# A change to a kernel

A Trainium2 kernel in raw Bass. Each change is traced through the code before it is run; then its result is given, and at the end why.

## The inputs

From the reference program:

~~~python
kernel_name = 'mk_xattn_ffn_d2_seqx_r4_0e161b'
~~~

The reference program's inputs, by name, type and shape:

~~~text
x: float32 [16, 128, 256]
ctx_1024: float32 [16, 128, 256]
mask_Bx1x1xS2_ik0: int32 [16, 1, 1, 128]
L0_xattn_Wq: float32 [256, 256]
L0_xattn_bq: float32 [256]
L0_xattn_Wk: float32 [256, 256]
L0_xattn_bk: float32 [256]
L0_xattn_Wv: float32 [256, 256]
L0_xattn_bv: float32 [256]
L0_xattn_gamma: float32 [256]
L0_xattn_beta: float32 [256]
L0_ffn_Wr: float32 [8, 256]
L0_ffn_br: float32 [8]
L0_ffn_Wl1: float32 [8, 256, 1024]
L0_ffn_bl1: float32 [8, 1024]
L0_ffn_Wl2: float32 [8, 512, 256]
L0_ffn_bl2: float32 [8, 256]
L0_ffn_biases_N: float32 [8]
L1_xattn_Wq: float32 [256, 1024]
L1_xattn_Wk: float32 [256, 1024]
L1_xattn_Wv: float32 [256, 1024]
L1_xattn_Wk_ip: float32 [256, 1024]
L1_xattn_Wv_ip: float32 [256, 1024]
L1_xattn_Wk_ap: float32 [256, 1024]
L1_xattn_Wv_ap: float32 [256, 1024]
L1_xattn_Wo: float32 [1024, 256]
L1_xattn_bo: float32 [256]
L1_xattn_rel_k: float32 [33, 64]
L1_xattn_rel_v: float32 [33, 64]
L1_xattn_alpha: float32 []
L1_xattn_beta: float32 []
L1_ffn_w1: float32 [1024, 256]
L1_ffn_conv_w: float32 [1024, 1, 3]
L1_ffn_conv_b: float32 [1024]
L1_ffn_w2: float32 [256, 1024]
~~~

## The kernel

This version passes the check below. Parts that the changes do not touch are left out, as marked.

~~~python
from contextlib import ExitStack
import itertools
import numpy as np
import concourse.bass as bass
from concourse import mybir
F32 = mybir.dt.float32
BF16 = mybir.dt.bfloat16
I32 = mybir.dt.int32
U32 = mybir.dt.uint32
ALU = mybir.AluOpType
ACT = mybir.ActivationFunctionType
X = mybir.AxisListType.X
P = 128
NB = 16
D = 256
KD = D // P
NH = 16
DH0 = D // NH
STRIP = 32
HPT = P // STRIP
MT0 = NH // HPT
SCALE0 = 1.0 / DH0 ** 0.5
MASKED_PARTS = (-998244352.0, -1753088.0, -2560.0)
assert sum(MASKED_PARTS) == -1.0e9
EPS0 = 1e-6
EPS = 1e-5
# ... lines 27 to 32 stand in the diff
KH = HE // P
ROWS_E = NB * P + P
N_TILES = (NB * P * TOPK + NE * (P - 1)) // P
class Link:
    def __init__(self, eng, sem, per):
        self.eng, self.sem, self.per, self.n, self.base = eng, sem, per, 0, 0
    def begin(self, b):
        self.base, self.n = b * self.per, 0
    def add(self, ins):
        ins.then_inc(self.sem, 1)
        self.n += 1
        assert self.n <= self.per, self.n
        return self.base + self.n
    def wait(self, count):
        apart(self.eng, self.sem, count)
    def __call__(self, ins):
        self.wait(self.add(ins))
    def end(self):
        assert self.n == self.per, (self.n, self.per)
def since(eng, sem, count):
    if isinstance(count, int) and count <= 0:
        return
    eng.wait_ge(sem, count)
def apart(eng, sem, count):
    if not isinstance(count, int):
        count = eng.to_reg(count)
        eng.wait_ge(sem, 1)
    since(eng, sem, count)
def constants():
    c = {}
    c["ident"] = np.eye(P, dtype=np.float32)
    c["before"] = np.triu(np.ones((P, P), np.float32), 1)
    c["ones"] = np.ones((P, P), np.float32)
    c["halves"] = np.concatenate([np.eye(P // 2, dtype=np.float32)] * 2)
    row = np.arange(P)
    c["side"] = np.stack([row % STRIP // DH0 == u for u in range(2)], axis=1).astype(np.float32)
    parts = np.zeros((P, 1), np.float32)
    for n, part in enumerate(MASKED_PARTS):
        parts[n::STRIP] = part
    c["masked"] = parts
    e = np.arange(NE, dtype=np.float32)
    c["expert"] = np.tile(e, (P, 1))
# ... lines 75 to 78 left out
    i, j = np.arange(P)[:, None], np.arange(TEXT)[None, :]
    c["behind_band"] = (j - i >= MAXREL).astype(np.float32)
# ... lines 81 to 88 left out
def layer0(nc, t, shared):
    with ExitStack() as ctx:
# ... lines 91 to 104 left out
        def sem(name):
            shared["semaphores"].append(nc.alloc_semaphore(name=name))
            return shared["semaphores"][-1]
# ... lines 108 to 111 left out
        ident, before, ones = cst("ident"), cst("before"), cst("ones")
# ... lines 113 to 138 left out
        qT = sb("a_qT", [P, KD, P])
        kT = sb("a_kT", [P, KD, 2, P])
        va = [sb(f"a_va{p}", [P, NH, STRIP]) for p in range(2)]
        soft = [[sb(f"a_soft{p}{h}", [P, HPT // 2, MT0, P]) for h in range(2)] for p in range(2)]
# ... lines 143 to 176 left out
        text_c = ctx.enter_context(nc.sbuf_tensor("a_text_c", [P, KD, EARLY_TILES * P], F32))
        text_v = [ctx.enter_context(nc.sbuf_tensor(f"a_text_v{k}", [P, 512], F32)) for k in range(TEXT_BANKS)]
        S = [ps(f"a_S{j}", [P, MT0, P]) for j in range(HPT)]
# ... lines 180 to 239 left out
        def text_part(n):
            k, at, w = n % TEXT_BANKS, n // 2 * P, n % 2 * 512
            return k, t["values"][0][at:at + P, w:w + 512], text_v[k][:, :], S[k][:, :, :].rearrange("p m n -> p (m n)")
# ... lines 243 to 247 left out
        def _(sp):
# ... lines 249 to 272 left out
            def steps(b, i, p):
# ... lines 274 to 283 left out
                if isinstance(b, int) and b == NB - 4:
                    sp.dma_start(text_w[:, :, :], t["L1_Wv0"].rearrange("(k p) n -> p k n", p=P)).then_inc(s_text, 16)
                    sp.dma_start(text_c[:, :, :], t["text_ctxT"].rearrange("p (c n) -> p c n", c=KD)[:, :, 0:EARLY_TILES * P])\
# ... lines 287 to 354 left out
        def _(act):
# ... lines 356 to 366 left out
            def queries(b, p):
                act.wait_ge(g["q_mm"], b + 1)
                since(act, g["s_mm"], b)
                for m in range(KD):
                    ins = nc.scalar.activation(qT[:, m, :], M[0][:, m * P:(m + 1) * P], ACT.Identity,
                                               bias=bqs[:, m:m + 1], scale=SCALE0)
# ... lines 373 to 378 left out
            def exps(b, p, h):
                act.wait_ge(g["s_max"], 2 * b + h + 1)
                since(act, g["p_mm"], 4 * (b - 1))
                for u in range(HPT // 2):
                    j = h * (HPT // 2) + u
                    for m in range(MT0):
                        ins = nc.scalar.activation(soft[p][h][:, u, m, :], S[j][:, m, :], ACT.Exp, bias=top[:, j, m:m + 1])
# ... lines 386 to 398 left out
            def exp_scores(b):
                act.wait_ge(g["score"], b + 1)
                nc.scalar.activation(escore[:, bass.ds(b, 1), :].rearrange("p o e -> p (o e)"), score[:, :], ACT.Exp,
                                     bias=negmax[:, 0:1]).then_inc(g["esc"], 1)
            def text_values(halves):
                for n in halves:
                    k, _, rows, bank = text_part(n)
                    act.wait_ge(text_mm, n + 1)
                    since(act, shared["s_text_out"][k], 16 * (n // TEXT_BANKS))
                    nc.scalar.activation(rows, bank, ACT.Copy).then_inc(text_sb, 1)
# ... lines 409 to 443 left out
        def _(pe):
# ... lines 445 to 472 left out
            def scores(b, p):
                strip = [slice(j * STRIP, (j + 1) * STRIP) for j in range(HPT)]
# ... lines 475 to 481 left out
                for c in range(KD):
                    for j, r in enumerate(strip):
                        ins = nc.tensor.matmul(S[j][:, 2 * c:2 * c + 2, :], qT[r, c, :], kT[r, c, :, :], start=False, stop=(c == KD - 1))
                ins.then_inc(g["s_mm"], 1)
            def probabilities(b, p, k):
# ... lines 487 to 493 left out
                for m in range(MT0):
                    ins = nc.tensor.transpose(M[k % 2][:, m * P:(m + 1) * P], soft[p][k // 2][:, k % 2, m, :], ident)
                ins.then_inc(g["p_mm"], 1)
            def attend(b, p):
# ... lines 498 to 500 left out
                for m in range(MT0):
                    for k in range(HPT):
                        strip, side = 2 * (m % 2) + k // 2, 2 * (m // 2) + k % 2
                        ins = nc.tensor.matmul(T[0][k * STRIP:(k + 1) * STRIP, m * P:(m + 1) * P], va[p][:, m * HPT + k, :],
                                               pT[strip][:, side, :], start=True, stop=True, tile_position=(0, k * STRIP))
# ... lines 506 to 529 left out
            def text_values(halves):
                for n in halves:
                    k, at, w = n % TEXT_BANKS, n // 2 * P, n % 2 * 512
# ... lines 533 to 536 left out
                    for c in range(KD):
                        ins = nc.tensor.matmul(S[k][:, :, :].rearrange("p m n -> p (m n)"), text_c[:, c, at:at + P], text_w[:, c, w:w + 512],
# ... lines 539 to 578 left out
        def _(dve):
# ... lines 580 to 777 left out
            for n in range(EARLY_HALVES - 4, EARLY_HALVES - 2):
                k, _, rows, bank = text_part(n)
                dve.wait_ge(text_mm, n + 1)
                dve.wait_ge(shared["s_text_out"][k], 16 * (n // TEXT_BANKS))
                nc.vector.tensor_copy(rows, bank).then_inc(text_dv, 1)
def experts(nc, t, shared):
    with ExitStack() as ctx:
# ... lines 785 to 788 left out
        def sem(name):
            shared["semaphores"].append(nc.alloc_semaphore(name=name))
            return shared["semaphores"][-1]
# ... lines 792 to 799 left out
        bias = [sb(f"b_bias{p}", [P, 2 * KH]) for p in range(2)]
# ... lines 801 to 835 left out
        def _(sp):
            def load(n, p):
                at = tile_row[0:1, n:n + 1] if isinstance(n, int) else tile_row[0:1, bass.ds(n, 1)]
                row = sp.value_load(at, min_val=0, max_val=NE * ROWS_E - P)
# ... lines 840 to 869 left out
        def _(act):
# ... lines 871 to 874 left out
            def activate(n, p):
# ... lines 876 to 878 left out
                for m in range(KH):
                    ins = nc.scalar.activation(gate[p][:, m, :], G[p][:, m, :], ACT.Silu, bias=bias[p][:, m:m + 1])
# ... lines 881 to 885 left out
            def steps(n, i, p):
# ... lines 887 to 890 left out
                if isinstance(n, int) and n == 3:
                    at = 0
                    for s, m in SHORT:
                        act.dma_start(shared["short"][:, at:at + KD * NB * m], t[f"short_ctxT{s}"]).then_inc(shared["s_short"], 16)
                        at += KD * NB * m
            by_tile(steps)(act)
        def expert_of(eng, n):
            at = tile_expert[0:1, n:n + 1] if isinstance(n, int) else tile_expert[0:1, bass.ds(n, 1)]
            return eng.value_load(at, min_val=0, max_val=NE - 1)
# ... lines 900 to 941 left out
        def _(dve):
# ... lines 943 to 959 left out
            def bias_columns(n, p, e):
                since(dve, g["silu"], n - 1)
                nc.vector.tensor_copy(bias[p][:, :], b1[:, bass.ds(e, 1), :].rearrange("p o m -> p (o m)")).then_inc(g["bias_sb"], 1)
# ... lines 963 to 970 left out
            def hidden(n, p):
# ... lines 972 to 974 left out
                for m in range(KH):
                    ins = nc.vector.scalar_tensor_tensor(hidT[p][:, m, :], U[p][:, m, :], bias[p][:, KH + m:KH + m + 1], gate[p][:, m, :],
# ... lines 977 to 1015 left out
DH1 = 64
INNER = NH * DH1
MT1 = INNER // P
NREL = 2 * MAXREL + 1
NSTEP = NREL - 1
BH = P // NSTEP
BT = NH // BH
STREAMS = [(0, TEXT), (TEXT, TEXT + IMG), (TEXT + IMG, P)]
NS = len(STREAMS)
SCALE1 = 1.0 / DH1 ** 0.5
RELW = P - 1 + TEXT
REL_LO = P - 1 - MAXREL
LAYER1_PARTS = 16
L1_EARLY = ["Wq", "Wk0", "Wk1", "Wk2", "Wv0", "Wv1"]
HS = NH // 2
MS = MT1 // 2
NPAIR = NB // 2
SHORT = [(s, z - a) for s, (a, z) in enumerate(STREAMS) if s]
NSHORT = P - TEXT
# ... lines 1035 to 1037 left out
VALUE_TILES = [(s, at, min(at + P, NB * ROWS_OF[s])) for s in range(NS) for at in range(0, NB * ROWS_OF[s], P)]
TEXT_TILES = sum(s == 0 for s, _, _ in VALUE_TILES)
FIRST_TILES = TEXT_TILES + 2
EARLY_TILES, TEXT_BANKS = 4, 4
EARLY_HALVES = 2 * EARLY_TILES
PAIR_TILES = [(m, m + 2) for m in range(0, MT1, 2)]
# ... lines 1044 to 1050 left out
TURNS_AHEAD = 2 * MT1 + 2 * AHEAD_TURNS + 2 * (len(VALUE_TILES) - EARLY_TILES) + 4
assert PAIR_TURNS % 2 == 0
class Turns:
    def __init__(self):
        self.n, self.bank = 0, 0
    @staticmethod
    def at(i, p):
        return i * PAIR_TURNS + p * EVEN_TURNS + TURNS_AHEAD - BEHIND_TURNS
    def begin(self, b, i, p):
        if not isinstance(b, int) or b == 2 * LOOP_END:
            self.n, self.bank = self.at(i, p), self.at(0, p) % 2
        else:
            assert b in (0, NB - 1) or (self.n == self.at(i, p) and self.bank == self.n % 2), (b, self.n)
    def next(self):
        n, k = self.n, self.bank
        self.n, self.bank = n + 1, 1 - k
        return n, k
class Front:
    def __init__(self, nc, t, shared, sb):
        def sem(name):
            shared["semaphores"].append(nc.alloc_semaphore(name=name))
            return shared["semaphores"][-1]
# ... lines 1073 to 1101 left out
    def normal(self, act, b, p):
        act.wait_ge(self.g["rstd"], b + 1)
        since(act, self.g["rnd"], b)
        self.nc.scalar.activation(self.xn[:, :], self.x_in[p][:, :], ACT.Identity, bias=self.rstd[:, 2:3], scale=self.rstd[:, 1:2])\
            .then_inc(self.g["xn"], 1)
    def rounded(self, act, b):
        act.wait_ge(self.g["inv1"], b + 1)
        since(act, self.g["xi"], b)
        self.nc.scalar.activation(self.rnd[:, :], self.xn[:, :], ACT.Identity, bias=self.round_up[:, 0:1], scale=self.inv1[:, 0:1])\
# ... lines 1111 to 1129 left out
def attention1(nc, t, shared):
    with ExitStack() as ctx:
# ... lines 1132 to 1135 left out
        def sem(name):
            shared["semaphores"].append(nc.alloc_semaphore(name=name))
            return shared["semaphores"][-1]
# ... lines 1139 to 1147 left out
        assert NE == MT1
# ... lines 1149 to 1151 left out
        relk = sb("c_steps_k", [P, 2 * NSTEP])
        steps_v = sb("c_steps_v", [P, DH1])
        first_row = sb("c_first_row", [P, DH1])
# ... lines 1155 to 1162 left out
        two = range(2)
# ... lines 1164 to 1173 left out
        xn = [sb(f"c_xn{p}", [P, D]) for p in two]
        xT = sb("c_xT", [P, KD, P])
        qT = [sb(f"c_qT{p}", [P, MT1, P]) for p in two]
        cT = sb("c_cT", [P, KD, 2, TEXT])
        kT = sb("c_kT", [P, MT1, 2, P])
        v = [sb(f"c_v{p}", [P, INNER]) for p in two]
        relw = [sb(f"c_relw{h}", [P, HS, RELW]) for h in two]
        bias = [sb(f"c_bias{p}", [P, NH, TEXT]) for p in two]
        soft = [sb(f"c_soft{p}", [P, NH, P]) for p in two]
        spare = shared["short"]
        short_c, at = {}, 0
        for s, n in SHORT:
            short_c[s] = spare[:, at:at + KD * NB * n].rearrange("p (c n) -> p c n", c=KD)
            at += KD * NB * n
        text_c = [a[:, :, :].rearrange("p h n -> p (h n)") for a in bias]
        value_c = {0: text_c, **{s: [short_c[s][:, c, :] for c in range(KD)] for s, _ in SHORT}}
        short_k = [[v[h][:, k * BG * NSHORT:(k + 1) * BG * NSHORT] for k in two] for h in range(NGROUP)]
        top = sb("c_top", [P, NS, NH])
        total = sb("c_total", [P, NS, NH])
        share = sb("c_share", [P, NS, NH])
        pT = [sb(f"c_pT{k}", [P, 4, P]) for k in range(4)]
        short_v = [[pT[2 * k + w][:, :, :].rearrange("p h n -> p (h n)") for w in two] for k in two]
        far = sb("c_far", [P, NH, TEXT])
        band = [sb(f"c_band{p}", [P, NH, NSTEP]) for p in two]
        bandT = sb("c_bandT", [P, BT, P])
        attT = sb("c_attT", [P, MT1, P])
        S = ps("c_S", [P, NH, P])
        T = [ps(f"c_T{k}", [P, 512]) for k in two]
        O = [ps(f"c_O{h}", [P, MS, P]) for h in two]
        rel_d = [nc.dram_tensor(f"rel_windows{p}", (P, NH, RELW), F32, kind="Internal").ap() for p in two]
        prob_d = t["prob_rows"]
        short_kd = nc.dram_tensor("short_keys", (P, MT1, NB * NSHORT), F32, kind="Internal").ap()
        value_d = t["values"]
        s_w = sem("c_weights")
        s_short = shared["s_short"]
        s_text = sem("c_text_context")
        s_kout = [[sem(f"c_short_keys_out{h}{k}") for k in two] for h in range(NGROUP)]
        s_vout = [sem(f"c_short_values_out{k}") for k in two]
        s_kin = sem("c_short_keys_in")
        s_vin = [sem(f"c_values_in{p}") for p in two]
        s_ctx = sem("c_context")
        s_late = sem("c_late_weights")
# ... lines 1216 to 1221 stand in the diff
        s_ffn = sem("c_ffn_weights")
        s_sums = sem("c_ffn_sums")
        s_total = sem("c_ffn_total")
        l_ffn = sem("cl_ffn")
        s_in = [sem(f"c_in{p}") for p in two]
        s_pick = [sem(f"c_picked{p}") for p in two]
        s_relout = [sem(f"c_relout{h}") for h in two]
        s_relin = [sem(f"c_relin{p}") for p in two]
        s_pout = [sem(f"c_pout{p}") for p in two]
        s_pin = [sem(f"c_pin{p}") for p in two]
        s_x3 = [sem(f"c_x3out{p}") for p in two]
        names = "filled emptied pick x2 var rstd xn x2b s_mm s_sub s_exp share soft tails bandv pv_mm o_mm o_sb y_mm x3"
        g = {n: sem("c_" + n) for n in names.split()}
        l_front, l_sum, l_pool = (sem("cl_" + n) for n in "front sum pool".split())
        l_softs = [sem(f"cl_soft{h}") for h in range(2)]
        W = [(relT["k"][:, :], t["L1_relk"]), (relT["v"][:, :], t["L1_relv"]),
             (steps_v[:, :], t["L1_relv_rows"]), (first_row[:, :], t["L1_relv_first"].partition_broadcast(P)), (bo[:, :], t["L1_bo"].partition_broadcast(P)),
             (alphas[:, :], t["L1_alphas"].partition_broadcast(P)),
             (taps[:, :, :], t["L1_conv_w"].rearrange("(m p) k -> p m k", p=P))]
        W_READY = 16 * len(W)
        def sheared(d, at, step, parts, width):
            part, head, _ = d.ap
            return bass.AP(d.tensor, d.offset + at, [[part[0] + step, parts], [head[0], NH], [1, width]])
        def by_batch(steps):
            def run(eng):
                for b in range(4):
                    steps(b, b // 2, b % 2, b == 0, False)
                with eng.Fori(2, LOOP_END) as i:
                    for p in range(2):
                        steps(i * 2 + p, i, p, False, False)
                for b in range(2 * LOOP_END, NB):
                    steps(b, b // 2, b % 2, False, b == NB - 1)
            return run
        def there(b):
            return not isinstance(b, int) or b < NB
        def back(b):
            return not isinstance(b, int) or b >= 0
        def rows_of(d, b):
            return d[bass.ds(b, 1)].rearrange("o p d -> (o p) d")
        block = ctx.enter_context(nc.Block())
        @block.sync
        def _(sp):
            def load(b, p):
                sp.dma_start(x_in[p][:, :], rows_of(t["x1"], b)).then_inc(s_in[p], 16)
            def load_context(b, p):
                sp.dma_start(cT[:, :, p, :], rows_of(t["ctxT"], b).rearrange("p (c n) -> p c n", c=KD)[:, :, 0:TEXT]).then_inc(s_ctx, 16)
            def load_keys(b, p):
                sp.dma_start(kT[:, :, p, TEXT:P], short_kd[:, :, bass.ds(b * NSHORT, NSHORT)]).then_inc(s_kin, 16)
            def load_values(b, p):
                for (a, z), d in zip(STREAMS, value_d):
                    sp.dma_start(v[p][a:z, :], d[bass.ds(b * (z - a), z - a)]).then_inc(s_vin[p], 16)
            def rel_in(b, i, p):
# ... lines 1274 to 1287 stand in the diff
            for p in two:
                load(p, p)
            for q in two:
                load_context(q, q)
            for dst, src in W:
                sp.dma_start(dst, src).then_inc(s_w, 16)
            for c in range(KD):
                sp.dma_start(text_c[c], t["text_ctxT"][:, c * NB * TEXT:(c + 1) * NB * TEXT]).then_inc(s_text, 16)
            sp.wait_ge(g["x2"], 1)
            load(2, 0)
            sp.wait_ge(g["emptied"], 2 * MT1)
            for name in ("Wv2", "Wo"):
                sp.dma_start(weights[name], t["L1_" + name].rearrange("(k p) n -> p k n", p=P)).then_inc(s_late, 16)
            sp.dma_start(wf[0].rearrange("p (k n) -> p k n", k=KD), t["L1_w1T"].rearrange("(k p) n -> p k n", p=P)).then_inc(s_ffn, 16)
            sp.dma_start(wf[1].rearrange("p (k n) -> p k n", k=MH), t["L1_w2T"].rearrange("(k p) n -> p k n", p=P)).then_inc(s_ffn, 16)
            for out in s_kout[0] + s_kout[1]:
# ... lines 1304 to 1309 stand in the diff
                sp.wait_ge(s_vout[k], 32 * len(VALUE_TILES[EARLY_TILES:][k::2]))
            for out in shared["s_text_out"]:
                sp.wait_ge(out, 16 * EARLY_HALVES // TEXT_BANKS)
            for q in two:
                load_values(q, q)
            apart(sp, g["filled"], TURNS_AHEAD)
            for q in two:
                load_context(2 + q, q)
            def steps(b, i, p, first, last):
                if there(b + 3):
                    apart(sp, g["x2"], b + 2)
                    load(b + 3, 1 - p)
                if p == 1 and there(b + 1):
                    apart(sp, g["s_mm"], 2 * b + 2)
                    for q in two:
                        load_keys(b + 1 + q, q)
                if not first and there(b + 1):
                    apart(sp, g["pv_mm"], 4 * b)
                    load_values(b + 1, 1 - p)
                if p == 1 and there(b + 3):
                    apart(sp, g["filled"], Turns.at(i, 1) + TO_KEYS)
                    for q in two:
                        load_context(b + 3 + q, q)
                if isinstance(b, int) and b == NB - 1:
                    for q in two:
                        sp.wait_ge(s_x3[q], 16)
                        feed.load(sp, q, q)
                prob_out(b, i, p)
                if back(b - 2):
                    store(b - 2, p)
                band_in(b, i, p)
                if there(b + 2):
                    rel_in(b + 2, i + 1, p)
            by_batch(steps)(sp)
            for p in two:
                store(NB - 2 + p, p)
            for p in two:
                sp.wait_ge(s_x3[p], 16 * (NB // 2))
        @block.gpsimd
        def _(pool):
            lk = Link(pool, l_pool, 1)
            def pick_rows(b, i, p):
                apart(pool, s_pick[p], 32 * i)
                nc.gpsimd.tensor_copy(pick[p][:, :], shared["tile_rows"][:, bass.ds(b, 1), :].rearrange("p o k -> p (o k)"))\
                    .then_inc(g["pick"], 1)
            def gather(b, p):
                apart(pool, g["x2"], b - 1)
                apart(pool, g["pick"], b + 1)
                for k in range(TOPK):
                    nc.gpsimd.indirect_dma_start(picked[p][k][:, :], None, t["expert_out"],
                                                 bass.IndirectOffsetOnAxis(pick[p][:, k:k + 1], 0)).then_inc(s_pick[p], 16)
            def inverse_std(b, p):
                apart(pool, g["var"], b + 1)
                lk.begin(b)
                lk(nc.gpsimd.tensor_scalar(rstd[p][:, 0:1], agg[p][:, 1:2], EPS, None, ALU.add))
                nc.gpsimd.tensor_tensor(rstd[p][:, 1:2], rstd[p][:, 0:1], shared["mhalf"][:, :], ALU.pow).then_inc(g["rstd"], 1)
            def residual(b, p):
                pool.wait_ge(g["x2"], b + 1)
                since(pool, g["x3"], b - 1)
                nc.gpsimd.tensor_tensor(x2b[p][:, :], x2[p][:, :], bo[:, :], ALU.add).then_inc(g["x2b"], 1)
            def normalise(b, p, h):
                hs = slice(h * HS, (h + 1) * HS)
                pool.wait_ge(g["share"], 2 * b + h + 1)
                for s, (a, z) in enumerate(STREAMS):
                    ins = nc.gpsimd.tensor_tensor(soft[p][:, hs, a:z], soft[p][:, hs, a:z],
                                                  share[:, s, hs].unsqueeze(2).to_broadcast([P, HS, z - a]), ALU.mult)
                ins.then_inc(g["soft"], 1)
            def tails(b, p):
                pool.wait_ge(g["soft"], 2 * b + 2)
                since(pool, g["bandv"], b)
                nc.gpsimd.tensor_tensor(far[:, :, :], soft[p][:, :, 0:TEXT],
                                        cst("behind_band").unsqueeze(1).to_broadcast([P, NH, TEXT]), ALU.mult).then_inc(g["tails"], 1)
            nc.gpsimd.memset(feed.round_up[:, :], ROUND).then_inc(feed.s_round, 1)
            for p in two:
                pick_rows(p, 0, p)
                gather(p, p)
            for h in two:
                nc.gpsimd.memset(relw[h][:, :, 0:REL_LO + 1], 0.0).then_inc(s_clear, 1)
            nc.gpsimd.memset(relk[:, :], 0.0).then_inc(s_clear, 1)
            inverse_std(0, 0)
            pick_rows(2, 1, 0)
            gather(2, 0)
            inverse_std(1, 1)
            pool.wait_ge(s_w, W_READY)
# ... lines 1394 to 1399 stand in the diff
                if there(b + 2):
                    inverse_std(b + 2, p)
                if there(b + 3):
                    pick_rows(b + 3, i + 1 + p, 1 - p)
                    gather(b + 3, 1 - p)
                for h in range(2):
                    normalise(b, p, h)
                tails(b, p)
            by_batch(steps)(pool)
            for q in two:
                feed.inverse_std(pool, q)
            feed.whole_rows(pool, 0, 0)
        @block.scalar
        def _(act):
            turns = Turns()
            def empty(dst, view, **kw):
                n, k = turns.next()
                act.wait_ge(g["filled"], n + 1)
                nc.scalar.activation(dst, view(T[k]), ACT.Copy, **kw).then_inc(g["emptied"], 1)
            def parts(m):
                return lambda bank: bank[:, :].rearrange("p (m n) -> p m n", m=m)
            def projected(dst, tiles):
                for a, z in tiles:
                    n = 2 * (z - a)
                    empty(dst[:, a:z, :, 0:TEXT].rearrange("p m q n -> p (m q) n"),
                          lambda bank: bank[:, 0:n * TEXT].rearrange("p (m n) -> p m n", m=n))
            def queries(p, halves):
                for u in halves:
                    empty(qT[p][:, u * MS:(u + 1) * MS, :], parts(MS), scale=SCALE1)
            def short_keys():
                def step(u, first):
                    for k in two:
                        m = u * 2 + k
                        for h in range(NGROUP):
                            turns.n = m * NGROUP + h
                            if not first:
                                act.wait_ge(s_kout[h][k], 16 * u)
                            empty(short_k[h][k], lambda bank: bank[:, 0:BG * NSHORT])
                        for h in range(NGROUP):
                            apart(act, g["emptied"], m * NGROUP + h + 1)
                            act.dma_start(short_kd[:, bass.ds(m, 1), h * BG * NSHORT:(h + 1) * BG * NSHORT].rearrange("p o n -> p (o n)"),
                                          short_k[h][k]).then_inc(s_kout[h][k], 16)
                step(0, True)
                with act.Fori(1, MT1 // 2) as u:
                    step(u, False)
                turns.n = NGROUP * MT1
            def values(tiles):
                for k in tiles:
                    s, a, z = VALUE_TILES[k]
                    since(act, s_vout[k % 2], 32 * ((k - EARLY_TILES) // 2))
                    for w in two:
                        empty(short_v[k % 2][w][0:z - a, :], lambda bank: bank[0:z - a, :])
                        act.wait_ge(g["emptied"], turns.n)
                        act.dma_start(value_d[s][a:z, w * 512:(w + 1) * 512], short_v[k % 2][w][0:z - a, :]).then_inc(s_vout[k % 2], 16)
            def rows():
                empty(xT[:, :, :], lambda bank: bank[:, 0:D].rearrange("p (c n) -> p c n", c=KD))
            def windows(b, i, p, halves, at):
                lo, hi = REL_LO + 1, REL_LO + NREL
                for h in halves:
                    n, k = turns.next()
                    act.wait_ge(g["filled"], n + 1)
                    since(act, s_relout[h], 16 * b)
                    r, w = T[k][:, 0:HS * NSTEP].rearrange("p (h r) -> p h r", h=HS), relw[h]
                    nc.scalar.activation(w[:, :, lo:hi], r, ACT.Copy)
                    nc.scalar.activation(w[:, :, hi:RELW], r[:, :, NSTEP - 1:NSTEP].to_broadcast([P, HS, RELW - hi]), ACT.Copy)\
# ... lines 1465 to 1471 stand in the diff
                nc.scalar.activation(soft[p][:, hs, :], soft[p][:, hs, :], ACT.Exp).then_inc(g["s_exp"], 1)
            def bands():
                empty(bandT[:, :, :], parts(BT))
            def attended(b):
                since(act, g["y_mm"], b)
                for h in two:
                    act.wait_ge(g["o_mm"], 2 * b + h + 1)
                    nc.scalar.activation(attT[:, h * MS:(h + 1) * MS, :], O[h][:, :, :], ACT.Copy).then_inc(g["o_sb"], 1)
            def probs(k):
                empty(pT[k][:, :, :], parts(4))
            short_keys()
            values(range(EARLY_TILES, TEXT_TILES))
            act.wait_ge(s_clear, 3)
            act.wait_ge(s_w, W_READY)
            nc.scalar.activation(tanhs[:, :], alphas[:, :], ACT.Tanh).then_inc(s_setup, 1)
            for q in two:
                rows()
                values((TEXT_TILES + q,))
                queries(q, two)
                windows(q, 0, q, two, 0)
            projected(kT, PAIR_TILES)
            values(range(FIRST_TILES, FIRST_TILES + 2))
            exps(0, 0, 0)
            values(range(FIRST_TILES + 2, FIRST_TILES + 4))
            exps(0, 0, 1)
            values(range(FIRST_TILES + 4, len(VALUE_TILES)))
            assert turns.n == TURNS_AHEAD
            for out in s_kout[0] + s_kout[1]:
                act.wait_ge(out, 16 * (MT1 // 2))
            def behind():
                for k in range(4):
                    probs(k)
            def steps(b, i, p, first, last):
                turns.begin(b, i, p)
                if isinstance(b, int) and b == 1:
                    for k in two:
                        act.wait_ge(s_vout[k], 32 * len(VALUE_TILES[EARLY_TILES:][k::2]))
                if not first:
                    behind()
                if there(b + 2):
                    rows()
                if not first:
# ... lines 1514 to 1542 left out
        def _(pe):
# ... lines 1544 to 1551 left out
            def transposes(parts):
                n, bank = turn()
                for j, part in enumerate(parts):
                    ins = nc.tensor.transpose(bank[0:part.shape[1], j * P:(j + 1) * P], part, ident)
                ins.then_inc(g["filled"], 1)
                return n
            def short_keys():
                for m in range(MT1):
                    for h in range(NGROUP):
                        _, bank = turn()
                        dst = bank[:, 0:BG * NSHORT].rearrange("p (b n) -> p b n", b=BG)
                        for s, n in SHORT:
                            a, z = (e - TEXT for e in STREAMS[s])
                            for c in range(KD):
                                ins = nc.tensor.matmul(dst[:, :, a:z], wk[s][:, c, m * P:(m + 1) * P],
                                                       short_c[s][:, c, h * BG * n:(h + 1) * BG * n].rearrange("p (b n) -> p b n", b=BG),
                                                       start=(c == 0), stop=(c == KD - 1))
                        ins.then_inc(g["filled"], 1)
            def values(tiles):
                for s, a, z in tiles:
                    for w in two:
                        n, bank = turn()
                        for c in range(KD):
                            ins = nc.tensor.matmul(bank[0:z - a, :], value_c[s][c][:, a:z], wv[s][:, c, w * 512:(w + 1) * 512],
                                                   start=(c == 0), stop=(c == KD - 1))
                        ins.then_inc(g["filled"], 1)
            def rows(b, p):
                pe.wait_ge(g["xn"], b + 1)
                return transposes([xn[p][:, c * P:(c + 1) * P] for c in range(KD)])
            def projected(weight):
                for first_tile, end in PAIR_TILES:
                    n, bank = turn()
                    dst = bank[:, 0:(end - first_tile) * 2 * TEXT].rearrange("p (m q n) -> p m q n", q=2, n=TEXT)
                    for m in range(first_tile, end):
                        for c in range(KD):
                            ins = nc.tensor.matmul(dst[:, m - first_tile, :, :], weight[:, c, m * P:(m + 1) * P], cT[:, c, :, :],
                                                   start=(c == 0), stop=(c == KD - 1))
                    ins.then_inc(g["filled"], 1)
            def queries(n_rows):
                taken(n_rows)
                for u in two:
                    n, bank = turn()
                    for j in range(MS):
                        m = u * MS + j
                        for c in range(KD):
                            ins = nc.tensor.matmul(bank[:, j * P:(j + 1) * P], wq[:, c, m * P:(m + 1) * P], xT[:, c, :],
                                                   start=(c == 0), stop=(c == KD - 1))
                    ins.then_inc(g["filled"], 1)
            def context(i):
                pe.wait_ge(s_ctx, 32 * (i + 1))
# ... lines 1602 to 1610 stand in the diff
                since(pe, g["s_sub"], 2 * (b - 1) + h + 1)
                for j in range(MS):
                    for a in two:
                        r = slice(a * DH1, (a + 1) * DH1)
                        m = h * MS + j
                        ins = nc.tensor.matmul(S[:, h * HS + a * MS + j, :], qT[p][r, m, :], kT[r, m, p, :], start=True, stop=True)
                ins.then_inc(g["s_mm"], 1)
            def probabilities(b, p, k):
                pe.wait_ge(g["soft"], 2 * b + k // 2 + 1)
                return transposes([soft[p][:, 4 * k + j, :] for j in range(4)])
            def weighted(b, p, k, n):
                taken(n)
                if k == 0:
                    since(pe, g["x3"], b)
                for j in range(4):
                    head = 4 * k + j
                    u, a = j // 2, j % 2
                    ins = nc.tensor.matmul(O[u][a * DH1:(a + 1) * DH1, k, :], v[p][:, head * DH1:(head + 1) * DH1], pT[k][:, j, :],
                                           start=(k == 0), stop=False)
                ins.then_inc(g["pv_mm"], 1)
            def bands(b, i, p):
                pe.wait_ge(g["bandv"], b + 1)
                pe.wait_ge(s_pin[p], 16 * (i + 1))
                return transposes([band[p][:, q * BH:(q + 1) * BH, :].rearrange("p h r -> p (h r)") for q in range(BT)])
            def band_values(n_bands):
                taken(n_bands)
                for q in range(BT):
# ... lines 1638 to 1644 stand in the diff
            def output(b):
                pe.wait_ge(g["o_sb"], 2 * b + 2)
                y = O[0][:, 0:KD, :].rearrange("p k n -> p (k n)")
                for m in range(MT1):
                    ins = nc.tensor.matmul(y, attT[:, m % 2 * MS + m // 2, :], wo[:, m, :], start=(m == 0), stop=(m == MT1 - 1))
                ins.then_inc(g["y_mm"], 1)
            fold_y = S[:, HS:HS + KD, :].rearrange("p k n -> p (k n)")
            def fold():
                pe.wait_ge(s_steps, 3)
                for m in range(MT1):
                    ins = nc.tensor.matmul(fold_y, first_v[:, :], wo[:, m, :], start=(m == 0), stop=(m == MT1 - 1))
                ins.then_inc(s_fold, 1)
            pe.wait_ge(s_short, 16 * len(SHORT))
            short_keys()
            pe.wait_ge(s_text, 16 * KD)
            values(VALUE_TILES[EARLY_TILES:TEXT_TILES])
            for q in two:
                n_rows = rows(q, q)
                values(VALUE_TILES[TEXT_TILES + q:TEXT_TILES + q + 1])
                queries(n_rows)
                pe.wait_ge(s_steps, 3)
                distances(q)
            pe.wait_ge(s_sums, 2)
            nc.tensor.matmul(O[0][:, 0, 0:2], cst("ones"), wsum[:, :], start=True, stop=True).then_inc(s_total, 1)
            pe.wait_ge(s_late, 32)
            fold()
            context(0)
            projected(wk[0])
            pe.wait_ge(g["emptied"], TURNS_AHEAD - 2 * (len(VALUE_TILES) - FIRST_TILES))
            scores(0, 0, 0, 0)
            pe.wait_ge(s_folded, 1)
            scores(0, 0, 0, 1)
            values(VALUE_TILES[FIRST_TILES:])
            pe.wait_ge(l_ffn, 1)
            pe.wait_ge(g["emptied"], TURNS_AHEAD)
            def attend(b, i, p, n, ks):
                pe.wait_ge(s_vin[p], 16 * NS * (i + 1))
                for k in ks:
                    weighted(b, p, k, n[k])
            def steps(b, i, p, first, last):
                turns.begin(b, i, p)
                n = []
# ... lines 1687 to 1717 left out
        def _(dve):
# ... lines 1719 to 1742 left out
            def less_max(b, i, p, h):
                lk = soft_l[h]
                lk.begin(b)
                hs = slice(h * HS, (h + 1) * HS)
                dve.wait_ge(s_relin[p], 16 * (i + 1))
                since(dve, s_pout[p], 16 * i)
                since(dve, g["tails"], b - 1)
                dve.wait_ge(g["s_mm"], 2 * b + h + 1)
                for s, (a, z) in enumerate(STREAMS):
                    m = top[:, s, hs].rearrange("p (m u) -> p m u", u=2)
                    if s == 0:
                        lk(nc.vector.tensor_tensor(paired(soft[p][:, hs, a:z]), by_head(S[:, hs, a:z]), paired(bias[p][:, hs, :]), ALU.add))
                        nc.vector.tensor_reduce(m, paired(soft[p][:, hs, a:z]), X, ALU.max)
# ... lines 1756 to 1758 left out
                for s, (a, z) in enumerate(STREAMS):
                    src = by_head(S[:, hs, a:z]) if s else paired(soft[p][:, hs, a:z])
                    m = top[:, s, hs].rearrange("p (m u) -> p m u", u=2).unsqueeze(3).to_broadcast([P, MS, 2, z - a])
                    ins = nc.vector.tensor_tensor(paired(soft[p][:, hs, a:z]), src, m, ALU.subtract)
                lk.end()
                ins.then_inc(g["s_sub"], 1)
            def shares(b, p, h):
                hs = slice(h * HS, (h + 1) * HS)
                sum_l.begin(2 * b + h)
                dve.wait_ge(g["s_exp"], 2 * b + h + 1)
                for s, (a, z) in enumerate(STREAMS):
                    ins = nc.vector.tensor_reduce(total[:, s, hs], soft[p][:, hs, a:z], X, ALU.add)
                sum_l(ins)
                since(dve, g["soft"], 2 * b + h - 1)
# ... lines 1773 to 1775 left out
            def ends(b, p):
                dve.wait_ge(g["tails"], b + 1)
                nc.vector.tensor_reduce(band[p][:, :, NSTEP - 1], far[:, :, :], X, ALU.add).then_inc(g["bandv"], 1)
            def output(b, i, p):
# ... lines 1780 to 1782 left out
                y = O[0][:, 0:KD, :].rearrange("p k n -> p (k n)")
# ... lines 1784 to 1790 left out
            for a in two:
                r = slice(a * DH1, (a + 1) * DH1)
                ins = nc.vector.tensor_scalar(relk[r, a * NSTEP:(a + 1) * NSTEP], relT["k"][r, 1:NREL], relT["k"][r, 0:1], None, ALU.subtract)
            ins.then_inc(s_steps, 1)
            nc.vector.tensor_tensor(steps_v[:, :], steps_v[:, :], first_row[:, :], ALU.subtract).then_inc(s_steps, 1)
# ... lines 1796 to 1806 left out
            link(nc.vector.tensor_scalar(wunit[:, :], O[0][:, 0, 0:2], 1.0 / W_N, FLOOR, ALU.mult, ALU.max))
# ... lines 1808 to 1813 left out
            nc.vector.tensor_tensor(bo[:, :], S[:, HS:HS + KD, :].rearrange("p k n -> p (k n)"), bo[:, :], ALU.add).then_inc(s_folded, 1)
# ... lines 1815 to 1834 left out
def feed_forward(nc, t, shared, out):
    with ExitStack() as ctx:
# ... lines 1837 to 1840 left out
        def sem(name):
            shared["semaphores"].append(nc.alloc_semaphore(name=name))
            return shared["semaphores"][-1]
# ... lines 1844 to 1848 left out
        two = range(2)
# ... lines 1850 to 1896 left out
        def tiles_of(half):
            return [(half * 2 + u + cross * MH // 2, cross, CV[half * 2 + cross][:, u * P:(u + 1) * P]) for u in two for cross in two]
# ... lines 1899 to 1943 left out
        def _(act):
# ... lines 1945 to 1952 left out
            def activate(b, p, half):
                if isinstance(b, int) and b == 0 and half == 0:
                    act.wait_ge(s_w, 16)
                act.wait_ge(g["cv_mm"], 2 * b + half + 1)
                since(act, g["rounded"], b - 1)
                for m, _, region in tiles_of(half):
                    ins = nc.scalar.activation(act_h[p][:, m // 2, :, m % 2], region, ACT.Silu, bias=cbias[:, m:m + 1])
# ... lines 1960 to 1964 left out
            def whole_columns(b, p):
                act.wait_ge(g["scaled"], b + 1)
                since(act, g["gi"], b)
                nc.scalar.activation(whole[:, :, :].rearrange("p (a u) n -> p a u n", u=2),
                                     act_h[p][:, :, :, :].rearrange("p a n u -> p a u n"), ACT.Identity, bias=round_up[:, 0:1]).then_inc(g["rounded"], 1)
# ... lines 1970 to 1994 left out
        def _(pe):
# ... lines 1996 to 2013 left out
            def convolve(b, p, half):
                if half == 0:
                    pe.wait_ge(g["h"], b + 1)
                apart(pe, g["silu"], 2 * (b - 1) + half + 1)
                tiles = tiles_of(half)
                for u, k in itertools.product(two, range(3)):
                    for m, cross, region in tiles[2 * u:2 * u + 2]:
                        for a in two:
                            r, c = a * HALF, (a ^ cross) * HALF
                            ins = nc.tensor.matmul(region[c:c + HALF, :], tap[r:r + HALF, m, k, :], hp[p][r:r + HALF, m, k:k + P],
                                                   start=(k == 0), stop=(k == 2), tile_position=(r, c))
# ... lines 2025 to 2113 left out
def build(nc, t, out, phases="ABC"):
    with ExitStack() as ctx:
# ... lines 2116 to 2150 left out
        t["prob_rows"] = [nc.dram_tensor(f"prob_rows{p}", (P, NH, BANDW), F32, kind="Internal").ap() for p in range(2)]
        with ExitStack() as moe:
            for name, shape in (("w1", [P, NE, KD, 2 * HE]), ("w2", [P, NE, KH, D]), ("b1", [P, NE, 2 * KH])):
                shared[name] = moe.enter_context(nc.sbuf_tensor("moe_" + name, shape, F32))
            def load_experts(eng, e, half):
# ... lines 2156 to 2158 left out
                rows = slice(half * P, (half + 1) * P)
                eng.dma_start(shared["w1"][:, bass.ds(e, 1), half, :], one(t["L0_Wl1"])[:, rows].rearrange("e p n -> p e n")).then_inc(s, 16)
                ks = slice(half * KH // 2, (half + 1) * KH // 2)
                eng.dma_start(shared["w2"][:, bass.ds(e, 1), ks, :].rearrange("p o k n -> p (o k) n"),
                              one(t["L0_Wl2"])[:, half * HE // 2:(half + 1) * HE // 2].rearrange("e (k p) n -> p (e k) n", p=P)).then_inc(s, 16)
# ... lines 2164 to 2192 left out
def layout(x, ctx_1024, mask_Bx1x1xS2_ik0, L0_xattn_Wq, L0_xattn_bq, L0_xattn_Wk, L0_xattn_bk, L0_xattn_Wv, L0_xattn_bv,
# ... lines 2194 to 2196 left out
    arrays = {
# ... lines 2198 to 2205 left out
        "text_ctxT": transposed_context(ctx_1024[:, :TEXT]),
# ... lines 2207 to 2221 left out
~~~

## The check

Each version is built for the chip and then run in the instruction-level simulator with its race detector on. The run must end, and the outputs must be finite and agree with the reference within bounds. A version can fail by a data race, a semaphore race, a deadlock, NaN or inf, wrong values, a read of memory that it has not written, or a refusal by the build. The simulator fills memory that was never written with NaN and refuses most reads of bytes that still belong to an earlier tile.

## Change 1, to the kernel above

~~~diff
--- before.py
+++ after.py
@@ -27,6 +27,7 @@
 TEXT, IMG = 77, 16
 MAXREL = 16
 BANDW = P + 2 * MAXREL
+NEAR = TEXT + MAXREL - 1
 NE = 8
 TOPK = 2
 HE = 512
@@ -1216,6 +1217,7 @@
         s_setup = sem("c_setup")
         s_alpha = sem("c_alpha")
         s_clear = sem("c_clear")
+        s_far = sem("c_far_rows")
         s_steps = sem("c_rel_steps")
         s_fold = sem("c_fold")
         s_folded = sem("c_folded")
@@ -1274,14 +1276,14 @@
                 for h in two:
                     apart(sp, s_relout[h], 16 * (b + 1))
                 since(sp, g["s_sub"], 2 * (b - 1))
-                sp.dma_start(bias[p][:, :, :], sheared(rel_d[p], P - 1, -1, P, TEXT)).then_inc(s_relin[p], 16)
+                sp.dma_start(bias[p][0:NEAR, :, :], sheared(rel_d[p], P - 1, -1, NEAR, TEXT)).then_inc(s_relin[p], 16)
             def prob_out(b, i, p):
                 apart(sp, g["soft"], 2 * b + 2)
                 since(sp, s_pin[p], 16 * i)
-                sp.dma_start(prob_d[p][:, :, MAXREL:MAXREL + TEXT], soft[p][:, :, 0:TEXT]).then_inc(s_pout[p], 16)
+                sp.dma_start(prob_d[p][0:NEAR, :, MAXREL:MAXREL + TEXT], soft[p][0:NEAR, :, 0:TEXT]).then_inc(s_pout[p], 16)
             def band_in(b, i, p):
                 sp.wait_ge(s_pout[p], 16 * (i + 1))
-                sp.dma_start(band[p][:, :, 0:NSTEP - 1], sheared(prob_d[p], 1, 1, P, NSTEP - 1)).then_inc(s_pin[p], 16)
+                sp.dma_start(band[p][0:NEAR, :, 0:NSTEP - 1], sheared(prob_d[p], 1, 1, NEAR, NSTEP - 1)).then_inc(s_pin[p], 16)
             def store(b, p):
                 sp.wait_ge(g["x3"], b + 1)
                 sp.dma_start(rows_of(t["x3"], b), x3[p][:, :]).then_inc(s_x3[p], 16)
@@ -1304,6 +1306,7 @@
                 sp.wait_ge(out, 16 * (MT1 // 2))
             for q in two:
                 load_keys(q, q)
+            sp.wait_ge(s_far, 4)
             for q in two:
                 rel_in(q, 0, q)
             for k in two:
@@ -1394,6 +1397,11 @@
             for m in range(MH):
                 for k in range(3):
                     nc.gpsimd.tensor_scalar(shared["tap"][:, m, k, :], cst("halves"), taps[:, m, k:k + 1], None, ALU.mult)
+            for p in two:
+                nc.gpsimd.memset(band[p][:, :, :], 0.0).then_inc(s_far, 1)
+            pool.wait_ge(g["filled"], 2 * MT1 + 2 * (TEXT_TILES - EARLY_TILES))
+            for p in two:
+                nc.gpsimd.memset(bias[p][:, :, :], 0.0).then_inc(s_far, 1)
             pool.wait_ge(s_folded, 1)
             def steps(b, i, p, first, last):
                 residual(b, p)
@@ -1465,7 +1473,7 @@
                         .then_inc(g["emptied"], 1)
                     act.wait_ge(g["emptied"], n + 1)
                     since(act, s_relin[p], 16 * i)
-                    act.dma_start(rel_d[p][:, h * HS:(h + 1) * HS, at:RELW], w[:, :, at:RELW]).then_inc(s_relout[h], 16)
+                    act.dma_start(rel_d[p][0:NEAR, h * HS:(h + 1) * HS, at:RELW], w[0:NEAR, :, at:RELW]).then_inc(s_relout[h], 16)
             def exps(b, p, h):
                 act.wait_ge(g["s_sub"], 2 * b + h + 1)
                 hs = slice(h * HS, (h + 1) * HS)
@@ -1602,9 +1610,10 @@
             def distances(p):
                 for u in two:
                     n, bank = turn()
-                    for j in range(MS):
-                        ins = nc.tensor.matmul(bank[:, j * 2 * NSTEP:(j + 1) * 2 * NSTEP], qT[p][:, u * MS + j, :], relk[:, :],
-                                               start=True, stop=True)
+                    for j, a in itertools.product(range(MS), two):
+                        half = slice(a * DH1, (a + 1) * DH1)
+                        ins = nc.tensor.matmul(bank[half, j * 2 * NSTEP:(j + 1) * 2 * NSTEP], qT[p][:, u * MS + j, half], relk[:, :],
+                                               start=True, stop=True, tile_position=(0, a * DH1))
                     ins.then_inc(g["filled"], 1)
             def scores(b, i, p, h):
                 pe.wait_ge(s_kin, 32 * (i + 1))
@@ -1638,7 +1647,7 @@
                     for u in two:
                         for a in two:
                             r = slice((2 * u + a) * NSTEP, (2 * u + a + 1) * NSTEP)
-                            ins = nc.tensor.matmul(O[u][a * DH1:(a + 1) * DH1, q, :], steps_v[r, :], bandT[r, q, :],
+                            ins = nc.tensor.matmul(O[u][a * DH1:(a + 1) * DH1, q, 0:NEAR], steps_v[r, :], bandT[r, q, 0:NEAR],
                                                    start=False, stop=(q == BT - 1), tile_position=(r.start, a * DH1))
                         if q == BT - 1:
                             ins.then_inc(g["o_mm"], 1)
~~~

### Trace

1. The hunks, in order.
 - `NEAR = TEXT + MAXREL - 1` = 77 + 16 - 1 = 92.
 - New semaphore `s_far`.
 - `rel_in` fills `bias[p]` rows 0..91 from `rel_d[p]`.
 - `prob_out` stores `soft[p]` rows 0..91 into `prob_d[p]`; `band_in` fills `band[p]` rows 0..91, columns 0..30.
 - SP waits `s_far` >= 4 before the first `rel_in`.
 - Pool clears `band[0..1]`, waits on `filled`, clears `bias[0..1]`, with four increments of `s_far`.
 - ACT stores only rows 0..91 of `relw` into `rel_d`.
 - `distances` splits each matmul into two of 64 output partitions, with `tile_position=(0, a * DH1)`, into bank `T`.
 - `band_values` covers columns 0..91 of `O[u]` and `bandT`.

2. Is 92 the right bound for `bias`? `sheared(rel_d[p], P - 1, -1, NEAR, TEXT)` reads, for row i and text column j, window column 127 - i + j. REL_LO = 127 - 16 = 111, and Pool zeroes `relw[h][:, :, 0:REL_LO + 1]`, columns 0..111. Row 91 with j = 76 reaches column 112, which is not zero. Row 92 with j = 76 reaches 111, which is zero, and every later row stays lower. Rows 92..127 should hold exact zeros, as the memset gives them. Row 0 reaches 127 + 76 = 203 = RELW - 1, in bounds. Rows 0..91 of `rel_d` come from the shortened ACT store, so each row read is written; the first call for each p has `at` = 0.

3. The same question for `band`. `sheared(prob_d[p], 1, 1, NEAR, NSTEP - 1)` reads column 1 + i + r, r = 0..30, where text begins at column 16. So j = i + r - 15. Row 91, r = 0 gives j = 76, the last text column; row 92 gives 77 and up, outside the text. Zeros are right for columns 0..30 of rows 92..127. Column 31 is written for all rows by `ends`, from `far`; the mask is j - i >= 16, and at i >= 92 it is zero. Whole rows 92..127 of `band` are therefore zero. The highest column read is 1 + 91 + 30 = 122, below BANDW = 160; the padding rows that remain in use are a subset of the earlier ones, with their initial fill in lines not printed and not changed.

4. Who still uses the bytes of `bias` when Pool clears them? `text_c = [a[:, :, :]... for a in bias]`: each is 16 x 77 = 1232 columns, holding the text context. Only PE reads it, through `value_c[0]` in `values(VALUE_TILES[EARLY_TILES:TEXT_TILES])`. TEXT_TILES is ceil(1232 / 128) = 10 if `ROWS_OF[0]` is 77, as the text allocation implies. PE increments `filled` once per turn: short keys give MT1 * NGROUP = 8 * 2 = 16. NGROUP is in an omitted line, but BG * NSHORT = 8 * 51 = 408 fits a bank while 16 * 51 = 816 does not, and TURNS_AHEAD also counts `2 * MT1`. The text tiles add 2 * 6 = 12. Pool waits for 16 + 12 = 28, the increment on the last text matmul. The Trainium skill's TensorE page says matmuls start and complete in program order, so all readers have finished. PE had waited `s_text` >= 32, so the DMA writes precede too. The following value tiles have s = 1 or 2 and read `short_c`. The overwrite is ordered.

5. Can the clears collide with later writers or readers? `sp.wait_ge(s_far, 4)` needs all four increments, so the value cannot be met by a subset. The first `rel_in` follows it, and so do all `prob_out` and `band_in` calls. DVE reads `bias` after `s_relin`, which the DMA issued after that wait raises; the untouched rows 92..127 are ordered by the same chain. `ends` writes `band` column 31 after `tails`, which descends from `soft`, from `s_exp`, from `s_sub`, from `s_relin`: again behind the clear. PE reads `band` after `s_pin` and `bandv`, both later. No later printed write touches rows 92..127 of `bias`, nor columns 0..30 of those rows of `band`, so zeros persist through b = 0, a middle b = 7 and b = 15.

6. Does the new SP wait close a cycle? Pool reaches the clears after `s_w`, two `inverse_std` calls and the tap products, then needs `filled` = 28. PE gets there with `s_short` and `s_text` loads, both issued without a dependence on the new wait, and ACT emptying banks; ACT's value stores wait only on its own DMAs. SP's earlier waits, `emptied` >= 16 and `s_kout`, are met by the same progress. Pool then waits for `s_folded` as before; `fold` needs `s_late`, and SP has issued those loads before its `s_far` wait. The first `rel_in` is needed by `less_max`, not by Pool before the clears. No printed edge returns from `s_relin` to `filled` = 28.

7. `distances`: are the values and operands the same? For a = 0 the stationary operand is `qT[p][:, m, 0:64]`, K = 128 and M = 64, output partitions 0..63; for a = 1 it is queries 64..127, output 64..127. The moving operand is `relk` whole, [128, 64]. Output row n still gets sum over k of qT[k, n] * relk[k, r]; only the output rows are divided. Output start 0 or 64 matches the column tile (0, 64), as the Trainium skill's TensorE page requires, and both use row tile 0.
 Each `start=True` clears bits in its bank and its two quadrants, while earlier j columns keep their data; nothing accumulates there. The two column tiles are in different quadrants of the bank, which the Trainium skill's PSUM page allows. Eight matmuls cover all 128 partitions and columns 0..255; ACT reads HS * NSTEP = 8 * 32 = 256 columns. `ins` is the last, a = 1, j = 3, so `filled` follows all in program order.

8. `band_values`: does the narrowing leave part of `O[u]` wrong or unopened? `weighted` writes all 128 columns of `O[u][.., k, :]`; k = 0 has `start=True`, k = 1..3 find clear bits and overwrite. Band matmuls add on columns 0..91. The missing columns 92..127 would have added `bandT` columns that are zero by step 3. `stop` falls only on q = 3, so blocks q = 0..2 never carried their own stop; the skill says `last_mm` has no observable effect on hardware. The operand is 32 rows by 92 columns, output 64 partitions by 92, and both sides agree. Row and column tiles are unchanged.

9. Remaining DMA forms. A 92-row outer dimension uses k = 4 engines over HWDGE (the largest divisor of 92 up to 16), and the sequencer supplies the other 12 increments, so 16 still means all data landed. Waits stay at multiples of 16. At 92 * 16 = 1472 runs, 368 an engine, the descriptor limit is far away. Partition is dim 0 on each SBUF side. The fp32 memsets are on SBUF, legal for Pool. One semaphore is added; the total cannot be formed from the printed lines.

10. Weighing: no fault was met. The riskiest new access is Pool's memset of `bias`, which still serves as the text context; `pool.wait_ge(g["filled"], 2 * MT1 + 2 * (TEXT_TILES - EARLY_TILES))` closes it ahead, and `sp.wait_ge(s_far, 4)` closes it behind. The dropped rows are exact zeros at the bound 92. The residual doubt lies in omitted lines, chiefly the semaphore total. The forecast is that the version passes.

Verdict before the run: it passes the check (chance of passing: 88 in 100).

### Result

The version passed the check. It also gave the right result on a Trainium2 chip.

## Why change 1 passed

A near version failed with a data race:

~~~text
RaceCondition: Serialization hazard (Pool instruction with Q7 core 4 writing SBUF partitions 64-79 then Pool instruction with Q7 core 0 writing SBUF partitions 64-79): the earlier instruction is Pool instruction #260 and engine Pool is only synchronized with Pool instructions through #235 when the current instruction issues; two Q7 cores both reading, or both writing, the same 16 SBUF partitions at the same time can corrupt data and hang the Pool engine (seen on trn2 hardware). Make the Pool engine wait for the earlier instruction's completion before it issues the current one.
Earlier instruction:
[cut]
~~~

From that version to this one:

~~~diff
--- before.py
+++ after.py
@@ -1399,8 +1399,8 @@
                     nc.gpsimd.tensor_scalar(shared["tap"][:, m, k, :], cst("halves"), taps[:, m, k:k + 1], None, ALU.mult)
             for p in two:
-                nc.gpsimd.memset(band[p][P // 2:P, :, :], 0.0).then_inc(s_far, 1)
+                nc.gpsimd.memset(band[p][:, :, :], 0.0).then_inc(s_far, 1)
             pool.wait_ge(g["filled"], 2 * MT1 + 2 * (TEXT_TILES - EARLY_TILES))
             for p in two:
-                nc.gpsimd.memset(bias[p][P // 2:P, :, :], 0.0).then_inc(s_far, 1)
+                nc.gpsimd.memset(bias[p][:, :, :], 0.0).then_inc(s_far, 1)
             pool.wait_ge(s_folded, 1)
             def steps(b, i, p, first, last):
~~~

The place that could most easily have broken is the pair of new Pool clears. They are needed only for rows 92 to 127, so clearing part of each tile looks enough. The passing version instead writes `nc.gpsimd.memset(band[p][:, :, :], 0.0)` and `nc.gpsimd.memset(bias[p][:, :, :], 0.0)`, both starting at partition 0.

In a Pool compute instruction the Q7 cores are counted from the operand's start partition. From start 0, core 4 serves partitions 64-79, as it does in the preceding tap products on `shared["tap"][:, m, k, :]`.

The near version used `band[p][P // 2:P, :, :]`. From start 64, core 0 serves 64-79. The message names exactly this: core 4 writing 64-79 in #260, then core 0 writing 64-79, with Pool synchronized with itself only through #235. The pair is likely the last tap product and the first `band` clear. The partitions collide although the tiles differ. The deciding rule comes from the message; the Trainium skill's GPSIMD page adds that consecutive Pool instructions are no barrier between cores.

The bytes are also safe. The `filled` wait for 28 follows the last text matmul that reads `bias` as `text_c`, and `sp.wait_ge(s_far, 4)` puts the clears before the 92-row loads.

The trace in hindsight. The forecast was right. Steps 4 and 5 decided it by ordering the `bias` clear between its old reader and its new loads; steps 2 and 3 showed that the dropped rows are zeros. One sentence of step 6 is false, without effect: ACT's value stores do not wait only on its own DMAs, since `act.wait_ge(g["emptied"], turns.n)` also holds each store for ACT's own copies. Step 6 also leaves out SP's `sp.wait_ge(g["x2"], 1)`; Pool waits for the same count in `gather(2, 0)` ahead of the clears, so that wait closes no cycle. The recount gives 112 and 111 at the bound, 16 + 12 = 28 on `filled`, and k = 4 with 368 runs an engine.

What is missing is the Q7 core map: step 9 closed the clears with "legal for Pool" and did not compare their start partition with that of neighbouring Pool instructions. Step 4 inferred NGROUP = 2 and took `ROWS_OF[0]` as 77; step 3 left the padding fill to omitted lines; step 9 left the semaphore total open. The pass settles that these broke nothing in this check.

To carry over, when a Pool memset is added among other Pool instructions, compare its start partition with theirs: a start of 64 after a start of 0 gives partitions 64-79 to a different Q7 core, and where both instructions write those partitions, without a wait on the earlier instruction's completion or an explicit drain that is a hazard even on different tiles.
